# A change to a kernel

A Trainium2 kernel in raw Bass. Each change is traced through the code before it is run; then its result is given, and at the end why.

## The inputs

From the reference program:

~~~python
kernel_name = 'mk_prb_d1_jaxref_1024_081cb2'
def setup_inputs(seed: int = 0):
    np.random.seed(seed)
    _w = jnp.asarray
    def _L0_attn_setup():
        import jax, jax.numpy as jnp
        import numpy as np
        import math
        B, T, C = (2, 2048, 1024)
        H = 16
        D = C // H
        def alibi_slopes(n_heads):
            start = 2.0 ** (-2.0 ** (-(math.log2(n_heads) - 3)))
            return jnp.asarray([start * start ** i for i in range(n_heads)], dtype=jnp.float32)
        key = jax.random.key(seed)
        ks = jax.random.split(key, 6)
        x = jax.random.normal(ks[0], (B, T, C), dtype=jnp.float32)
        W_attn = jax.random.normal(ks[1], (C, 3 * C), dtype=jnp.float32) * 0.02
        b_attn = jnp.zeros((3 * C,), dtype=jnp.float32)
        W_proj = jax.random.normal(ks[2], (C, C), dtype=jnp.float32) * 0.02
        b_proj = jnp.zeros((C,), dtype=jnp.float32)
        temperature = jnp.ones((1,), dtype=jnp.float32) * 2.0
        return {'x': x, 'W_attn': W_attn, 'b_attn': b_attn, 'W_proj': W_proj, 'b_proj': b_proj, 'temperature': temperature}
    _L0_attn_in = _L0_attn_setup()
    def _L0_ffn_setup():
        import jax, jax.numpy as jnp
        import numpy as np
        DIM = 1024
        HIDDEN = 3072
        SCALE = 1.0 / 127.0
        def _dequant(w_int, dtype):
            return w_int.astype(dtype) * jnp.asarray(SCALE, dtype)
        key = jax.random.key(seed)
        k_x, k_g, k_u, k_d = jax.random.split(key, 4)
        x = jax.random.normal(k_x, (4, 2048, DIM), dtype=jnp.float32)
        w_gate = jax.random.randint(k_g, (HIDDEN, DIM), -127, 128, dtype=jnp.int32)
        w_up = jax.random.randint(k_u, (HIDDEN, DIM), -127, 128, dtype=jnp.int32)
        w_down = jax.random.randint(k_d, (DIM, HIDDEN), -127, 128, dtype=jnp.int32)
        return {'x': x, 'w_gate': w_gate, 'w_up': w_up, 'w_down': w_down}
    _L0_ffn_in = _L0_ffn_setup()
    _d = {
        "L0_attn_x": _L0_attn_in["x"],
        "L0_attn_W_attn": _L0_attn_in["W_attn"],
        "L0_attn_b_attn": _L0_attn_in["b_attn"],
        "L0_attn_W_proj": _L0_attn_in["W_proj"],
        "L0_attn_b_proj": _L0_attn_in["b_proj"],
        "L0_attn_temperature": _L0_attn_in["temperature"],
        "L0_ffn_w_gate": _L0_ffn_in["w_gate"],
        "L0_ffn_w_up": _L0_ffn_in["w_up"],
        "L0_ffn_w_down": _L0_ffn_in["w_down"],
    }
    _x0 = _d["L0_attn_x"]
    _d["L0_attn_x"] = jax.random.normal(jax.random.fold_in(jax.random.key(seed), 1), (8, 2048, 1024), dtype=_x0.dtype)
    del _x0
    return _d
~~~

## The kernel

This version passes the check below. Parts that the changes do not touch are left out, as marked.

~~~python
import contextlib
import math
import numpy as np
import ml_dtypes
import concourse.bass as bass
import concourse.mybir as mybir
from concourse.bass_utils import run_bass_kernel_spmd
from concourse.alu_op_type import AluOpType
F32 = mybir.dt.float32
BF16 = mybir.dt.bfloat16
I32 = mybir.dt.int32
AF = mybir.ActivationFunctionType
AX = mybir.AxisListType
BF = ml_dtypes.bfloat16
C = 1024
H = 16
HID = 3072
DC = C // 128
HCN = HID // 128
HCP = HCN // 2
# ... lines 21 to 36 stand in the diff
NT = 16
# ... lines 38 to 79 stand in the diff
    total = NF_ATT * 16 * 216
    lo, hi = -10000.0, 10000.0
    for _ in range(60):
# ... lines 83 to 87 left out
    done, out = 0.0, []
# ... lines 89 to 93 left out
FM = gate_up_plan()
GU = [("g", 0)]
for _f in range(1, NF):
# ... lines 97 to 105 stand in the diff
        return [(0, 0), (1, 0)]
    at = [(i - 1, 0)] if 3 <= i <= NT else []
    if 11 <= i <= NT:
# ... lines 109 to 117 left out
        for tt, half in v_at(i):
# ... lines 119 to 131 left out
def ended(k, what):
    m0 = FM[k - 1] if k else 0
    return [GU[m // 8][1] for m in range(m0, FM[k]) if m % 8 == 7 and GU[m // 8][0] == what]
# ... lines 135 to 152 stand in the diff
    def din(name, shape, dt):
        return nc.dram_tensor(name, shape, dt, kind="ExternalInput").ap()
    xin = din("xin", [T, C], F32)
    wqk_r = din("wqk_r", [NHP, 128, 2048], F32)
# ... lines 157 to 164 left out
    wd_r = din("wd_r", [HCP, 128, 2048], I32)
# ... lines 166 to 169 left out
    st = contextlib.ExitStack()
    with st:
        E = st.enter_context
        sem = {s: E(nc.semaphore(s)) for s in SEMS}
        def sb(stack, name, shape, dt):
            return stack.enter_context(nc.sbuf_tensor(name, shape, dt))
        ident_s = sb(st, "ident_s", [128, 128], BF16)
        bqk_s = sb(st, "bqk_s", [128, 16], F32)
        bv_s = sb(st, "bv_s", [128, DC], F32)
        bv127_s = sb(st, "bv127_s", [128, DC], F32)
        temp_s = sb(st, "temp_s", [128, 1], F32)
        t8_s = sb(st, "t8_s", [128, 1], F32)
        cvec_s = sb(st, "cvec_s", [128, 1], F32)
        eps_s = sb(st, "eps_s", [128, 1], F32)
        junk_s = sb(st, "junk_s", [128, 2], F32)
        invs_s = sb(st, "invs_s", [128, NHP], F32)
        cv8_s = sb(st, "cv8_s", [128, NHP], F32)
        cbq_s = sb(st, "cbq_s", [128, NHP], F32)
        cm = sb(st, "cm", [128, 12], F32)
        rc = sb(st, "rc", [128, 8], F32)
# ... lines 190 to 200 left out
        gh_s = [sb(st, f"gh_s{i}", [128, 512], BF16) for i in range(2)]
        hst = [sb(st, f"hst{i}", [128, 512], BF16) for i in range(4)]
# ... lines 203 to 211 stand in the diff
        wqk_b = [sb(st, f"wqk_b{i}", [128, 2048], BF16) for i in range(2)]
        qst, kst = [None, None], [None, None]
        qst[0] = sb(st, "qst0", [128, T], BF16)
        kst[0] = sb(st, "kst0", [128, T], BF16)
        ramp = sb(st, "ramp", [128, T], F32)
        qst[1] = sb(st, "qst1", [128, T], BF16)
        kst[1] = sb(st, "kst1", [128, T], BF16)
        with contextlib.ExitStack() as first:
            xstage = [sb(first, f"xstage{i}", [128, C], F32) for i in range(4)]
            wv_f = [sb(first, f"wv_f{i}", [128, 1024], F32) for i in range(4)]
            wv_b = sb(first, "wv_b", [128, DC * C], BF16)
            xn_st = [sb(first, f"xn_st{i}", [128, C], BF16) for i in range(4)]
# ... lines 224 to 239 stand in the diff
            ps_r = s4.enter_context(nc.psum_tensor("ps_r", [128, 1536], F32))
        with contextlib.ExitStack() as s5:
            ps_dn = s5.enter_context(nc.psum_tensor("ps_dn", [128, 4096], F32))
        block = E(nc.Block())
        slope = _slopes()
        hb = [hb0, hb1]
        xT3 = xnT.rearrange("p (d t) -> p d t", d=DC)
        VY5 = VY.rearrange("p (s t j d) -> p s t j d", s=NHP + 1, t=NT, j=2)
        def ring(*what):
# ... lines 249 to 267 stand in the diff
                if c >= 4:
                    e.wait_ge(sem["a_cv"], c - 3)
                e.dma_start(out=wv_f[c % 4][:, :], in_=wv_r[c, :, :]).then_inc(sem[f"l_wv{c % 4}"], 16)
            def turn(n, r, blocks):
                _, _, b0, _ = row(n, r)
                e.dma_start_transpose(
                    out=pt[n % 3][:, b0 * 128:(b0 + blocks) * 128].rearrange("p (k q) -> p k q", q=128),
                    in_=pr[n % 3][:, b0 * 128:(b0 + blocks) * 128]).then_inc(
                        sem[f"l_t{'abs'[r]}{n % 3}"], 16)
            def store_h(f):
                hc, tb = gu_of(f)
                e.wait_ge(sem["v_h"], f + 1)
# ... lines 280 to 283 left out
                    e.wait_ge(sem["g_lw" if (t - 3) % 2 == 0 else "a_lw"], (t - 3) // 2 + 1)
# ... lines 285 to 294 left out
            load_x(2)
            for c in range(2, 4):
# ... lines 297 to 349 stand in the diff
            e.wait_ge(sem["s_h3"], 16 * HCN)
            while t < NLATE:
                load_late(t)
                if t == HCP - NEARLY:
                    e.dma_start(out=bias_b[:, :], in_=bproj[:, :].broadcast_to([128, C])).then_inc(
# ... lines 355 to 359 left out
            for tb in range(2, NTB):
                e.wait_ge(sem[f"s_h{tb}"], 16 * HCN)
                e.wait_ge(sem["p_d"], 4 * (tb - 1))
# ... lines 363 to 398 stand in the diff
                    c = t + NEARLY
                    e.tensor_copy(wdres[:, c * 2048:(c + 1) * 2048], late_i[t % 3][:, :]).then_inc(
                        sem["g_lw"], 1)
# ... lines 402 to 404 left out
                        sem["g_lw"], 1)
            def silu(f):
                e.wait_ge(sem["a_th"], f + 1)
                e.tensor_scalar(th_s[f % 2][:, :], th_s[f % 2][:, :], 1.0, 1.0, AluOpType.add,
                                AluOpType.mult).then_inc(sem["g_th"], 1)
                e.wait_ge(sem["g_th"], f + 1)
                e.wait_ge(sem["a_g"], f + 1)
                if f >= 2:
                    e.wait_ge(sem["v_h"], f - 1)
                e.tensor_tensor(gs_s[f % 2][:, :], th_s[f % 2][:, :], gh_s[f % 2][:, :],
                                AluOpType.mult).then_inc(sem["g_s"], 1)
            e.memset(VY.rearrange("p (s g d) -> p s g d", s=NHP + 1, d=VW)[:, 1:, :, 64:65], 1.0).then_inc(
                sem["g_set"], 1)
            e.iota(ramp[:, :], [[1, T]], base=-T, channel_multiplier=0,
                   allow_small_or_imprecise_dtypes=True).then_inc(sem["g_set"], 1)
# ... lines 420 to 467 stand in the diff
            while t < NLATE:
                convert_late(t)
                t += 2
            e.wait_ge(sem["g_gu"], 2 * HCN)
# ... lines 472 to 474 left out
                    e.wait_ge(sem["v_out"], 2 * (tt - 1))
# ... lines 476 to 480 left out
                                    AluOpType.add).then_inc(sem["g_xr"], 1)
            e.wait_ge(sem["l_xr1"], 16 * (NT // 2))
            e.tensor_tensor(xres[1][:, :], xres[1][:, :], bias_b[:, :], AluOpType.add).then_inc(sem["g_xr"], 1)
        @block.vector
        def _(e):
            e.memset(eps_s[:, :], 1e-5).then_inc(sem["v_t"], 1)
            def stats(i):
                b = i % 4
                e.wait_ge(sem[f"l_x{b}"], 16 * (i // 4 + 1))
                for k in range(2):
                    e.bn_stats(st6[b][:, 6 * k:6 * k + 6], xstage[b][:, k * 512:(k + 1) * 512]).then_inc(
# ... lines 492 to 566 stand in the diff
                e.scalar_tensor_tensor(hst[f % 4][:, :], ring("u", f), 1.0 / 127.0, gs_s[f % 2][:, :],
                                       AluOpType.mult, AluOpType.mult).then_inc(sem["v_h"], 1)
# ... lines 569 to 576 stand in the diff
                gate_times_up(f)
            for tt in range(NT):
                e.wait_ge(sem["g_xr"], tt + 1)
# ... lines 580 to 590 left out
                                           AluOpType.mult, AluOpType.add).then_inc(sem["v_out"], 1)
        @block.scalar
        def _(e):
            def evac_qk(p, u):
                tc = u // 2
                e.wait_ge(sem["p_qk"], 8 * p + u + 1)
                if p == 0 and u == 0:
                    e.wait_ge(sem["v_cbq"], 3)
# ... lines 599 to 607 left out
                    e.wait_ge(sem["g_s"], f - 1)
# ... lines 609 to 628 left out
                e.wait_ge(sem["v_ln"], 4 * i + 3 - (1 if i > 2 else 0))
                e.activation(sd[b][:, :], mv[b][:, 1:2], AF.Sqrt, bias=eps_s[:, :]).then_inc(sem["a_sd"], 1)
            def turned_x(i):
                e.wait_ge(sem["p_xT"], i + 1)
# ... lines 633 to 635 left out
            e.dma_start(out=ident_s[:, :], in_=ident[:, :]).then_inc(sem["l_id"], 16)
# ... lines 637 to 639 left out
                e.dma_start(out=dst, in_=src).then_inc(sem["l_const"], 16)
            e.wait_ge(sem["v_t"], 1)
# ... lines 642 to 651 left out
            for i in range(3, NT + 4):
                if i < NT:
                    deviation(i)
                for tt, half in v_at(i - 2):
                    e.wait_ge(sem["p_v"], V_ORDER["v", tt, half] + 1)
                    if tt == 0 and half == 0:
                        e.wait_ge(sem["g_set"], 1)
                    e.activation(VY5[:, 1 + half * 4:5 + half * 4, tt, :, 0:64],
                                 ring("v", tt, half).rearrange("p (s j d) -> p s j d", j=2, d=64),
                                 AF.Copy).then_inc(sem["a_v"], 1)
                if qk0_at(i - 2) is not None:
                    evac_qk(0, 2 * qk0_at(i - 2))
                    evac_qk(0, 2 * qk0_at(i - 2) + 1)
                if i <= NT:
# ... lines 666 to 683 stand in the diff
                e.wait_ge(sem[f"l_yt{p % 2}"], 16 * (p // 2 + 1))
# ... lines 685 to 710 stand in the diff
                    e.wait_ge(sem["v_out"], 2 * tt + 2)
                    e.dma_start(out=out_d[tt * 128:(tt + 1) * 128, :], in_=outsb[tt % 2][:, :]).then_inc(
# ... lines 713 to 715 left out
                    e.wait_ge(sem["v_out"], 2 * tt + half + 1)
# ... lines 717 to 722 left out
        def _(e):
# ... lines 724 to 735 left out
                    e.wait_ge(sem["v_h"], of[0] + 1)
# ... lines 737 to 745 left out
                mm.then_inc(sem["p_qk"], 1)
            def gate_up(m0, m1):
                for m in range(m0, m1):
                    s, dc = divmod(m, 8)
                    what, f = GU[s]
                    hc, tb = gu_of(f)
                    if dc == 0:
                        bank_free(what, f)
                        if what == "g":
                            e.wait_ge(sem["g_gu"], 2 * hc + 2)
                    w = wubuf[hc % 2] if what == "u" else wgbuf[hc % 2]
                    mm = e.matmul(ring(what, f), w[:, dc * 128:(dc + 1) * 128],
                                  xnT[:, dc * T + tb * 512:dc * T + tb * 512 + 512],
                                  start=(dc == 0), stop=(dc == DC - 1))
# ... lines 760 to 766 stand in the diff
                    mm = e.matmul(ps_s[:, i % 2 * 1024 + dc * 128:i % 2 * 1024 + dc * 128 + 128],
                                  xn_st[i % 4][:, dc * 128:(dc + 1) * 128], ident_s[:, :],
                                  start=(dc % 4 == 0), stop=(dc % 4 == 3))
                mm.then_inc(sem["p_xT"], 1)
            def value(tt, half):
# ... lines 772 to 774 left out
                for dc in range(DC):
                    if tt == 0 and dc % 2 == 0:
                        e.wait_ge(sem["a_cv"], half * 4 + dc // 2 + 1)
                    mm = e.matmul(ps, xnT[:, dc * T + tt * 128:dc * T + (tt + 1) * 128],
                                  wv_b[:, half * 4096 + dc * 512:half * 4096 + dc * 512 + 512],
                                  start=(dc == 0), stop=(dc == DC - 1))
                mm.then_inc(sem["p_v"], 1)
            e.wait_ge(sem["l_id"], 16)
            for i in range(NT + 2):
# ... lines 784 to 787 left out
                if qk0_at(i) is not None:
                    if i == 5:
                        e.wait_ge(sem["a_cq"], 1)
                    q_or_k(0, 2 * qk0_at(i))
                    q_or_k(0, 2 * qk0_at(i) + 1)
# ... lines 793 to 816 stand in the diff
                    e.wait_ge(sem["a_v"], 2 * NT)
# ... lines 818 to 825 stand in the diff
                mid = m0 + (FM[k] - m0 + 1) // 2
                if k < NSB:
                    score_batch(k)
# ... lines 829 to 835 stand in the diff
                    weighted(n, r)
                gate_up(mid, FM[k])
            gate_up(NF_ATT * 16, NF * 16)
            def down(tt, hc, half):
                tb, ts = divmod(tt, 4)
                r0 = tt % 4 * 1024 + half * 512
                return e.matmul(ps_dn[:, r0:r0 + 512], hb[tb % 2][:, hc * 512 + ts * 128:hc * 512 + ts * 128 + 128],
                                wdres[:, hc * 1024 + half * 512:hc * 1024 + half * 512 + 512],
# ... lines 844 to 862 stand in the diff
                        e.wait_ge(sem["a_lw"], (c - NEARLY) // 2 + 1)
                if hc == HCN - 2:
# ... lines 865 to 870 stand in the diff
                if tt == 0:
                    e.wait_ge(sem["a_yb"], NHP)
                    e.wait_ge(sem["g_lw"], (NLATE + 1) // 2)
                    e.wait_ge(sem["a_lw"], NLATE // 2)
                if tt >= 4:
                    e.wait_ge(sem["v_out"], 2 * (tt - 3))
                    if ts == 0:
                        e.wait_ge(sem[f"l_hb{tb % 2}"], 16 * (tb // 2 + 1))
                if tt == NT - 1:
                    for half in range(2):
                        for hc in range(HCN):
                            down(tt, hc, half)
                        for p in range(NHP):
                            mm = project(tt, p, half)
# ... lines 885 to 933 left out
    T = int(L0_attn_x.shape[1])
# ... lines 935 to 948 left out
~~~

## The check

Each version is built for the chip and then run in the instruction-level simulator with its race detector on. The run must end, and the outputs must be finite and agree with the reference within bounds. A version can fail by a data race, a semaphore race, a deadlock, NaN or inf, wrong values, a read of memory that it has not written, or a refusal by the build. The simulator fills memory that was never written with NaN and refuses most reads of bytes that still belong to an earlier tile.

## Change 1, to the kernel above

~~~diff
--- before.py
+++ after.py
@@ -21,16 +21,18 @@
 NHP = H // 2
 VW = 65
 VS = 16 * 2 * VW
-NU = 8 * NHP
+UNITS = [(14 - j, j) for j in range(7)] + [(15,), (7,)]
+NUP = len(UNITS)
+NU = NUP * NHP
 LAG = 3
-NF_ATT = 88
+NF_ATT = 92
 SEMS = (
-    "l_id", "l_const", "l_x0", "l_x1", "l_x2", "l_x3", "l_wv0", "l_wv1", "l_wv2", "l_wv3", "l_wq", "l_st",
+    "l_id", "l_const", "l_x0", "l_x1", "l_x2", "l_x3", "l_wv0", "l_wv1", "l_wv2", "l_wv3", "l_wq", "l_st", "l_sf",
     "l_bp", "l_lw0", "l_lw1", "l_lw2", "s_h0", "s_h1", "s_h2", "s_h3",
     "l_ta0", "l_ta1", "l_ta2", "l_tb0", "l_tb1", "l_tb2", "l_ts0", "l_ts1", "l_ts2", "l_yt0", "l_yt1",
     "l_hb0", "l_hb1", "l_hc", "l_xr0", "l_xr1", "s_out0", "s_out1",
-    "g_set", "g_th", "g_s", "g_gu", "g_wq", "g_wd", "g_lw", "g_xr",
-    "v_t", "v_cbq", "v_ln", "v_xn", "v_mx", "v_rc", "v_y", "v_h", "v_out",
+    "g_set", "g_xn", "g_th", "g_s", "g_gu", "g_wq", "g_wd", "g_lw", "g_xr",
+    "v_t", "v_cbq", "v_ln", "v_mx", "v_rc", "v_y", "v_h", "v_out",
     "a_sd", "a_xe", "a_cv", "a_cq", "a_v", "a_k", "a_e", "a_th", "a_g", "a_yb", "a_lw", "a_t",
     "p_xT", "p_v", "p_qk", "p_s", "p_av", "p_g", "p_u", "p_d", "p_dl",
 )
@@ -38,42 +40,65 @@
 NTB = 4
 NF = NTB * HCN
 def unit_of(n):
-    p, x = divmod(n, 8)
-    return p, x, x if p % 2 == 0 else 7 - x
-def y_block(p, tt):
-    j = tt if tt < 8 else 15 - tt
-    x = j if p % 2 == 0 else 7 - j
-    return 2 * x + (1 if tt < 8 else 0)
-def batch_of(k):
-    n, b = divmod(k, 3)
-    j = unit_of(n)[2]
-    if b == 0:
-        return n, 15 - j, 0, 1024
-    if b == 1:
-        return n, 15 - j, 1024, (8 - j) * 128
-    return n, j, 0, (j + 1) * 128
-NSB = 3 * NU
-NST = 3 * (NU + LAG)
+    p, x = divmod(n, NUP)
+    return p, x, UNITS[x]
+def y_at(x):
+    return sum(len(rows) for rows in UNITS[:x])
+def y_block(tt):
+    return [i for rows in UNITS for i in rows].index(tt)
+def batches_of(x):
+    rows = UNITS[x]
+    if rows == (15,):
+        return [[(0, 0, 1024)], [(0, 1024, 1024)]]
+    if rows == (7,):
+        return [[(0, 0, 1024)]]
+    i, j = rows
+    return [[(0, 0, 1024)], [(0, 1024, (i - 7) * 128), (1, 0, (j + 1) * 128)]]
+STEPS = [(n, b) for n in range(NU) for b in range(len(batches_of(n % NUP)))]
+NSB = len(STEPS)
+STEPS += [(n, b) for n in range(NU, NU + LAG) for b in range(2)]
+NST = len(STEPS)
+def last_of(k):
+    return k + 1 == NST or STEPS[k + 1][0] != STEPS[k][0]
+SUMS = [(k, seg, g) for k in range(NSB) for seg in range(len(batches_of(STEPS[k][0] % NUP)[STEPS[k][1]]))
+        for g in range(2)]
+SUM_AT = {what: o for o, what in enumerate(SUMS)}
+ROW_AT = {}
+for _k, _seg, _g in SUMS:
+    _n, _b = STEPS[_k]
+    ROW_AT[_n, 2 * batches_of(_n % NUP)[_b][_seg][0] + _g] = SUM_AT[_k, _seg, _g]
+EXPS = [(n, r) for n in range(NU) for r in range(2 * len(UNITS[n % NUP]))]
+EXP_AT = {what: o for o, what in enumerate(EXPS)}
+FIRST_OF = {n: k for k, (n, b) in reversed(list(enumerate(STEPS)))}
+def sums_before(k):
+    return SUM_AT[k, 0, 0] if k < NSB else len(SUMS)
+def turns(kind, n):
+    if kind != "s":
+        return 16 * (n // 3 + 1)
+    return 16 * sum(1 for m in range(n % 3, n + 1, 3) if len(UNITS[m % NUP]) == 2)
 def rows_at(k):
-    n, b = divmod(k, 3)
+    n, b = STEPS[k]
     n -= LAG
-    if n < 0 or n >= NU:
+    if n < 0:
         return []
-    return [[(n, 0)], [(n, 1), (n, 2), (n, 3)], []][b]
+    rows = [(n, r) for r in range(2 * len(UNITS[n % NUP]))]
+    if b == 0 and not last_of(k):
+        return rows[:1]
+    return rows[1:] if b else rows
 def qk_at(k):
-    n, b = divmod(k, 3)
-    p, x, _ = unit_of(n)
-    return (p + 1, x) if b == 0 and n < NU - 8 else None
+    n, b = STEPS[k]
+    p, x = divmod(n, NUP)
+    return (p + 1, x) if b == 0 and x < 8 and p < NHP - 1 else None
 def gate_up_plan():
     room = []
     for k in range(NST):
+        n, b = STEPS[k]
         if k < NSB:
-            t = 2 * (295 + 1.06 * batch_of(k)[3])
+            t = sum(2 * (295 + 1.06 * w) for _, _, w in batches_of(n % NUP)[b])
         else:
-            t = 1500.0
-        for n, r in rows_at(k):
-            j = unit_of(n)[2]
-            t -= 30 * ((16 - j) if r < 2 else (j + 1))
+            t = 4500.0
+        for m, r in rows_at(k):
+            t -= 30 * (UNITS[m % NUP][r // 2] + 1)
         if qk_at(k) is not None:
             t -= 8 * 216
         room.append(t)
@@ -97,9 +122,9 @@
     GU += [("g", _f), ("u", _f - 1)]
 GU.append(("u", NF - 1))
 def gu_of(f):
-    if f < NF_ATT:
+    if f < NF - 8:
         return f // 4, f % 4
-    f -= NF_ATT
+    f -= NF - 8
     return HCN - 2 + f % 4 // 2, f // 4 * 2 + f % 2
 def v_at(i):
     if i == 1:
@@ -135,18 +160,19 @@
 def ended_late(what):
     return [GU[m // 8][1] for m in range(NF_ATT * 16, NF * 16) if m % 8 == 7 and GU[m // 8][0] == what]
 def extra_loads():
-    out = {}
+    items = {}
     for p in range(2, NHP):
-        f = FM[24 * (p - 2)] // 16 + 1 if p > 2 else 6
-        f = f + (2 - f) % 4
-        out[f] = ("q", p)
-    f = FM[24 * 7] // 16 + 1
-    f = f + (2 - f) % 4
+        f = FM[FIRST_OF[NUP * (p - 2)]] // 16 + 1
+        f += (1 - f) % 4
+        items[f], items[f + 2] = ("q", p, 0), ("q", p, 1)
+    f = FM[FIRST_OF[NUP * (NHP - 1)]] // 16 + 1
+    f += (1 - f) % 2
     for c in range(3):
-        out[f + 4 * c] = ("d", c)
-    return out
+        items[f + 4 * c], items[f + 4 * c + 2] = ("d", c, 0), ("d", c, 1)
+    return items
 EXTRA = extra_loads()
-NEARLY = sum(1 for what in EXTRA.values() if what[0] == "d")
+EXTRAS = [("q", 1, 0), ("q", 1, 1)] + [EXTRA[f] for f in sorted(EXTRA)]
+NEARLY = sum(1 for what in EXTRAS if what[0] == "d") // 2
 NLATE = HCP - NEARLY + 4
 def build_program(T):
     nc = bass.Bass("TRN2", target_bir_lowering=False)
@@ -203,9 +229,10 @@
         VY = sb(st, "VY", [128, (NHP + 1) * VS], BF16)
         with contextlib.ExitStack() as late:
             xres = [sb(late, f"xres{i}", [128, C], F32) for i in range(2)]
+        stage_i = sb(st, "stage_i", [128, 2048], I32)
         with contextlib.ExitStack() as other:
-            stage_i = sb(other, "stage_i", [128, 2048], I32)
-        stage_f = sb(st, "stage_f", [128, 2048], F32)
+            stage_d = sb(other, "stage_d", [128, 1024], I32)
+        stage_f = sb(st, "stage_f", [128, 1024], F32)
         ysb = [sb(st, f"ysb{i}", [128, T], BF16) for i in range(2)]
         with contextlib.ExitStack() as late:
             wdres = sb(late, "wdres", [128, HCP * 2048], BF16)
@@ -224,16 +251,17 @@
             st6 = [sb(first, f"st6_{i}", [128, 12], F32) for i in range(4)]
             mv = [sb(first, f"mv{i}", [128, 2], F32) for i in range(4)]
             sd = [sb(first, f"sd{i}", [128, 1], F32) for i in range(4)]
+            wq_f = sb(first, "wq_f", [128, 2048], F32)
             rs = [sb(first, f"rs{i}", [128, 1], F32) for i in range(4)]
-        sc = sb(st, "sc", [128, 2 * 17 * 128], F32)
+        sc = sb(st, "sc", [128, 2 * 16 * 128], F32)
         with contextlib.ExitStack() as late:
             late_i = [sb(late, f"late_i{i}", [128, 2048], I32) for i in range(3)]
         with contextlib.ExitStack() as late:
             late_f = [sb(late, f"late_f{i}", [128, 2048], F32) for i in range(3)]
-        pr = [sb(st, f"pr{i}", [128, 34 * 128], BF16) for i in range(3)]
+        pr = [sb(st, f"pr{i}", [128, 32 * 128], BF16) for i in range(3)]
         with contextlib.ExitStack() as late:
             hb0 = sb(late, "hb0", [128, HCN * 512], BF16)
-        pt = [sb(st, f"pt{i}", [128, 34 * 128], BF16) for i in range(3)]
+        pt = [sb(st, f"pt{i}", [128, 32 * 128], BF16) for i in range(3)]
         with contextlib.ExitStack() as s4:
             ps_s = s4.enter_context(nc.psum_tensor("ps_s", [128, 2048], F32))
             ps_y = s4.enter_context(nc.psum_tensor("ps_y", [128, 512], F32))
@@ -249,19 +277,20 @@
             b = PLACE[what] % 3
             return ps_r[:, b * 512:(b + 1) * 512]
         def row(n, r):
-            p, _, j = unit_of(n)
-            long, short = 16 - j, j + 1
-            return ((15 - j, 2 * p, 0, long), (15 - j, 2 * p + 1, long, long),
-                    (j, 2 * p, 2 * long, short), (j, 2 * p + 1, 2 * long + short, short))[r]
+            p, _, rows = unit_of(n)
+            long = rows[0] + 1
+            if r < 2:
+                return rows[0], 2 * p + r, r * long, long
+            short = rows[1] + 1
+            return rows[1], 2 * p + r - 2, 2 * long + (r - 2) * short, short
         def scores(n, r, c0, w):
-            long = 16 - unit_of(n)[2]
-            o = r % 2 * 17 * 128 + (long * 128 if r >= 2 else 0) + c0
+            o = r % 2 * 16 * 128 + ((unit_of(n)[2][0] + 1) * 128 if r >= 2 else 0) + c0
             return sc[:, o:o + w]
         @block.sync
         def _(e):
             def load_x(i):
                 if i >= 4:
-                    e.wait_ge(sem["v_xn"], i - 3)
+                    e.wait_ge(sem["g_xn"], i - 3)
                 e.dma_start(out=xstage[i % 4][:, :], in_=xin[i * 128:(i + 1) * 128, :]).then_inc(
                     sem[f"l_x{i % 4}"], 16)
             def load_wv(c):
@@ -297,53 +326,53 @@
                 load_wv(c)
             for i in range(3, 6):
                 load_x(i)
-            e.dma_start(out=stage_f[:, :], in_=wqk_r[0, :, :]).then_inc(sem["l_wq"], 16)
+            e.dma_start(out=wq_f[:, :], in_=wqk_r[0, :, :]).then_inc(sem["l_wq"], 16)
             for i in range(6, 11):
                 load_x(i)
             for c in range(4, 8):
                 load_wv(c)
             for i in range(11, NT):
                 load_x(i)
+            def turn_y(p):
+                e.wait_ge(sem["v_y"], NUP * (p + 1))
+                e.dma_start_transpose(out=VY[:, p * VS:p * VS + T].rearrange("p (k q) -> p k q", q=128),
+                                      in_=ysb[p % 2][:, :]).then_inc(sem[f"l_yt{p % 2}"], 16)
             for k in range(NST):
-                if k < NSB and k % 3 == 1:
-                    n = k // 3
+                n, b = STEPS[k]
+                if k < NSB and last_of(k):
                     if n >= 3:
                         e.wait_ge(sem["p_av"], n - 2)
                     for r in range(2):
-                        e.wait_ge(sem["a_e"], 4 * n + r + 1)
+                        e.wait_ge(sem["a_e"], EXP_AT[n, r] + 1)
                         turn(n, r, row(n, r)[3])
-                if k < NSB and k % 3 == 2:
-                    n = k // 3
-                    e.wait_ge(sem["a_e"], 4 * n + 4)
-                    turn(n, 2, 2 * row(n, 2)[3])
+                    if len(unit_of(n)[2]) == 2:
+                        e.wait_ge(sem["a_e"], EXP_AT[n, 3] + 1)
+                        turn(n, 2, 2 * row(n, 2)[3])
                 for f in ended(k, "u"):
                     store_h(f)
-                n = k // 3 - LAG
-                if k % 3 == 1 and n >= 0 and n % 8 == 7:
-                    p = n // 8
-                    e.wait_ge(sem["v_y"], n + 1)
-                    e.dma_start_transpose(out=VY[:, p * VS:p * VS + T].rearrange("p (k q) -> p k q", q=128),
-                                          in_=ysb[p % 2][:, :]).then_inc(sem[f"l_yt{p % 2}"], 16)
+                if b == 0 and n > LAG and (n - LAG) % NUP == 0:
+                    turn_y((n - LAG) // NUP - 1)
                 if k == NSB + 2:
-                    e.wait_ge(sem["v_mx"], 2 * NSB)
-                    e.wait_ge(sem["a_e"], 4 * NU)
-                    for n in range(NU - 3, NU):
+                    e.wait_ge(sem["v_mx"], len(SUMS))
+                    e.wait_ge(sem["a_e"], len(EXPS))
+                    for t in range(3):
                         for x in "abs":
-                            e.wait_ge(sem[f"l_t{x}{n % 3}"], 16 * (n // 3 + 1))
-                    for t in range(3):
+                            e.wait_ge(sem[f"l_t{x}{t}"], turns(x, NU - 3 + t))
                         load_late(t)
+            stored = sum(1 for k in range(NST) for f in ended(k, "u") if gu_of(f)[1] == 0)
             e.wait_ge(sem["p_av"], NU)
-            e.wait_ge(sem["s_h0"], 16 * (HCN - 2))
+            e.wait_ge(sem["s_h0"], 16 * stored)
             e.dma_start(out=hb0[:, 0:(HCN - 2) * 512], in_=h_sc[0, :, 0:(HCN - 2) * 512]).then_inc(
                 sem["l_hc"], 16)
+            turn_y(NHP - 1)
             t = 3
             for f in ended_late("u"):
                 store_h(f)
-                if f == NF_ATT + 3:
+                if f == NF - 5:
                     e.wait_ge(sem["s_h0"], 16 * HCN)
                     e.dma_start(out=hb0[:, (HCN - 2) * 512:], in_=h_sc[0, :, (HCN - 2) * 512:]).then_inc(
                         sem["l_hb0"], 16)
-                if f > NF_ATT and t < HCP - NEARLY:
+                if f >= NF - 3:
                     load_late(t)
                     t += 1
             e.wait_ge(sem["s_h2"], 16 * HCN)
@@ -363,36 +392,43 @@
                 e.dma_start(out=hb[tb % 2][:, :], in_=h_sc[tb, :, :]).then_inc(sem[f"l_hb{tb % 2}"], 16)
         @block.gpsimd
         def _(e):
-            staged = {"n": 0}
             def load_gu(h):
                 if h >= 1:
                     e.wait_ge(sem["g_gu"], 2 * h)
                 e.dma_start(out=stage_i[:, 0:1024], in_=wg_r[h, :, :]).then_inc(sem["l_st"], 16)
                 e.dma_start(out=stage_i[:, 1024:2048], in_=wu_r[h, :, :]).then_inc(sem["l_st"], 16)
-                staged["n"] += 32
             def convert_gu(h):
-                e.wait_ge(sem["l_st"], staged["n"])
+                e.wait_ge(sem["l_st"], 32 * (h + 1))
                 if h >= 2:
                     e.wait_ge(sem["p_u"], 4 * (h - 1))
                 e.tensor_copy(wgbuf[h % 2][:, :], stage_i[:, 0:1024]).then_inc(sem["g_gu"], 1)
                 e.tensor_copy(wubuf[h % 2][:, :], stage_i[:, 1024:2048]).then_inc(sem["g_gu"], 1)
-            def load_wq(p):
-                e.dma_start(out=stage_f[:, :], in_=wqk_r[p, :, :]).then_inc(sem["l_st"], 16)
-                staged["n"] += 16
-            def convert_wq(p):
-                e.wait_ge(sem["l_st"], staged["n"])
-                if p >= 2:
-                    e.wait_ge(sem["p_qk"], 8 * (p - 1))
-                e.tensor_copy(wqk_b[p % 2][:, :], stage_f[:, :]).then_inc(sem["g_wq"], 1)
-            def load_wd(c):
-                e.dma_start(out=stage_i[:, :], in_=wd_r[c, :, :]).then_inc(sem["l_st"], 16)
-                staged["n"] += 16
-            def convert_wd(c):
-                e.wait_ge(sem["l_st"], staged["n"])
-                e.wait_ge(sem["p_qk"], 8 * NHP)
-                if c >= 2:
-                    e.wait_ge(sem["p_s"], 2 * (NSB - 24))
-                e.tensor_copy(wdres[:, c * 2048:(c + 1) * 2048], stage_i[:, :]).then_inc(sem["g_wd"], 1)
+            def load_extra(o):
+                kind, c, half = EXTRAS[o]
+                if o >= 1:
+                    e.wait_ge(sem["g_wq"], min(o, 2 * (NHP - 1)))
+                if o > 2 * (NHP - 1):
+                    e.wait_ge(sem["g_wd"], o - 2 * (NHP - 1))
+                if kind == "q":
+                    e.dma_start(out=stage_f[:, :], in_=wqk_r[c, :, half * 1024:(half + 1) * 1024]).then_inc(
+                        sem["l_sf"], 16)
+                else:
+                    e.dma_start(out=stage_d[:, :], in_=wd_r[c, :, half * 1024:(half + 1) * 1024]).then_inc(
+                        sem["l_sf"], 16)
+            def convert_extra(o):
+                kind, c, half = EXTRAS[o]
+                e.wait_ge(sem["l_sf"], 16 * (o + 1))
+                if kind == "q":
+                    if c >= 2:
+                        e.wait_ge(sem["p_qk"], 8 * (c - 1))
+                    e.tensor_copy(wqk_b[c % 2][:, half * 1024:(half + 1) * 1024], stage_f[:, :]).then_inc(
+                        sem["g_wq"], 1)
+                else:
+                    e.wait_ge(sem["p_qk"], 8 * NHP)
+                    if c >= 2:
+                        e.wait_ge(sem["p_s"], sums_before(FIRST_OF[NUP * (NHP - 1)]))
+                    e.tensor_copy(wdres[:, c * 2048 + half * 1024:c * 2048 + (half + 1) * 1024],
+                                  stage_d[:, :]).then_inc(sem["g_wd"], 1)
             def convert_late(t):
                 e.wait_ge(sem[f"l_lw{t % 3}"], 16 * (t // 3 + 1))
                 if t < HCP - NEARLY:
@@ -420,48 +456,43 @@
             e.wait_ge(sem["g_set"], 2)
             e.affine_select(ramp[:, T - 128:T], ramp[:, T - 128:T], [[-1, 128]], AluOpType.is_ge, -1e38, base=0,
                             channel_multiplier=1).then_inc(sem["g_set"], 1)
-            e.wait_ge(sem["v_xn"], NT - 3)
-            e.wait_ge(sem["a_cq"], 1)
-            load_gu(0)
+            for i in range(NT):
+                b = i % 4
+                e.wait_ge(sem["v_ln"], 4 * i + 4 + (3 if 2 <= i < NT - 1 else 0))
+                if i >= 4:
+                    e.wait_ge(sem["p_xT"], i - 3)
+                e.tensor_scalar(xn_st[b][:, :], xstage[b][:, :], mv[b][:, 0:1], rs[b][:, :],
+                                AluOpType.subtract, AluOpType.mult).then_inc(sem["g_xn"], 1)
+                if i == NT - 4:
+                    load_gu(0)
+            load_extra(0)
             convert_gu(0)
             load_gu(1)
+            convert_extra(0)
+            load_extra(1)
             convert_gu(1)
-            e.wait_ge(sem["g_gu"], 4)
-            load_wq(1)
-            convert_wq(1)
-            e.wait_ge(sem["g_wq"], 1)
             load_gu(2)
+            convert_extra(1)
+            load_extra(2)
             def gate_and_loads(f):
                 silu(f)
                 h, x = divmod(f, 4)
                 if x == 0 and 2 <= h + 1 < HCN:
                     convert_gu(h + 1)
-                    e.wait_ge(sem["g_gu"], 2 * (h + 2))
-                    if f + 2 in EXTRA:
-                        kind, c = EXTRA[f + 2]
-                        if kind == "q":
-                            load_wq(c)
-                        else:
-                            load_wd(c)
-                    elif h + 2 < HCN:
+                    if h + 2 < HCN:
                         load_gu(h + 2)
                 if f in EXTRA:
-                    kind, c = EXTRA[f]
-                    if kind == "q":
-                        convert_wq(c)
-                        e.wait_ge(sem["g_wq"], c)
-                    else:
-                        convert_wd(c)
-                        e.wait_ge(sem["g_wd"], c + 1)
-                    if h + 2 < HCN:
-                        load_gu(h + 2)
+                    o = EXTRAS.index(EXTRA[f])
+                    convert_extra(o)
+                    if o + 1 < len(EXTRAS):
+                        load_extra(o + 1)
             for k in range(NST):
                 for f in ended(k, "g"):
                     gate_and_loads(f)
             t = 0
             for f in ended_late("g"):
                 gate_and_loads(f)
-                if f == NF_ATT + max(t, 1):
+                if f in (NF - 3, NF - 2):
                     convert_late(t)
                     t += 2
             e.wait_ge(sem["v_h"], NF)
@@ -492,75 +523,76 @@
                         sem["v_ln"], 1)
                 e.wait_ge(sem["v_ln"], 4 * i + 2 - (1 if i > 2 else 0))
                 e.bn_aggr(mv[b][:, :], st6[b][:, :]).then_inc(sem["v_ln"], 1)
-            def normed(i):
+            def inverse(i):
                 b = i % 4
                 e.wait_ge(sem["a_sd"], i + 1)
                 e.reciprocal(rs[b][:, :], sd[b][:, :]).then_inc(sem["v_ln"], 1)
-                e.wait_ge(sem["v_ln"], 4 * i + 4 + (3 if 2 <= i < NT - 1 else 0))
-                if i >= 4:
-                    e.wait_ge(sem["p_xT"], i - 3)
-                e.tensor_scalar(xn_st[b][:, :], xstage[b][:, :], mv[b][:, 0:1], rs[b][:, :],
-                                AluOpType.subtract, AluOpType.mult).then_inc(sem["v_xn"], 1)
             for i in range(2):
                 stats(i)
-                normed(i)
-            e.wait_ge(sem["l_const"], 16 * 4)
-            e.tensor_scalar(t8_s[:, :], temp_s[:, :], 8.0, None, AluOpType.mult).then_inc(sem["v_t"], 1)
-            e.wait_ge(sem["v_t"], 2)
-            e.reciprocal(cvec_s[:, :], t8_s[:, :]).then_inc(sem["v_t"], 1)
-            e.wait_ge(sem["v_t"], 3)
-            e.tensor_scalar(cv8_s[:, :], invs_s[:, :], cvec_s[:, :], None, AluOpType.mult).then_inc(
-                sem["v_cbq"], 1)
-            e.wait_ge(sem["v_cbq"], 1)
-            e.tensor_tensor(cbq_s[:, :], bqk_s[:, 0:NHP], cv8_s[:, :], AluOpType.mult).then_inc(
-                sem["v_cbq"], 1)
-            e.tensor_scalar(bv127_s[:, :], bv_s[:, :], 127.0, None, AluOpType.mult).then_inc(
-                sem["v_cbq"], 1)
+                inverse(i)
             for i in range(2, NT + 1):
                 if i < NT:
                     stats(i)
                 if i > 2:
-                    normed(i - 1)
+                    inverse(i - 1)
+                if i == 5:
+                    e.wait_ge(sem["l_const"], 16 * 4)
+                    e.tensor_scalar(t8_s[:, :], temp_s[:, :], 8.0, None, AluOpType.mult).then_inc(sem["v_t"], 1)
+                    e.wait_ge(sem["v_t"], 2)
+                    e.reciprocal(cvec_s[:, :], t8_s[:, :]).then_inc(sem["v_t"], 1)
+                    e.wait_ge(sem["v_t"], 3)
+                    e.tensor_scalar(cv8_s[:, :], invs_s[:, :], cvec_s[:, :], None, AluOpType.mult).then_inc(
+                        sem["v_cbq"], 1)
+                    e.wait_ge(sem["v_cbq"], 1)
+                    e.tensor_tensor(cbq_s[:, :], bqk_s[:, 0:NHP], cv8_s[:, :], AluOpType.mult).then_inc(
+                        sem["v_cbq"], 1)
+                    e.tensor_scalar(bv127_s[:, :], bv_s[:, :], 127.0, None, AluOpType.mult).then_inc(
+                        sem["v_cbq"], 1)
             def biased(k):
-                n, i, c0, w = batch_of(k)
-                p, _, j = unit_of(n)
-                b = k % 3
-                wide = (i + 1) * 128
-                for g in range(2):
-                    e.wait_ge(sem["p_s"], 2 * k + g + 1)
-                    if k == 0:
-                        e.wait_ge(sem["g_set"], 3)
-                        e.wait_ge(sem["p_v"], 2 * NT)
-                    if n and b < 2:
-                        e.wait_ge(sem["a_e"], 4 * (n - 1) + 2 * b + g + 1)
-                    at = n % 2 * 6 + 2 * b + g
-                    start = 3.0e38
-                    if b == 1:
-                        e.wait_ge(sem["v_mx"], 2 * (k - 1) + g + 1)
-                        start = cm[:, at - 2:at - 1]
-                    e.tensor_tensor_reduce(scores(n, g + (2 if b == 2 else 0), c0, w),
-                                           ps_s[:, g * 1024:g * 1024 + w],
-                                           ramp[:, T - wide + c0:T - wide + c0 + w], -slope[2 * p + g], start,
-                                           AluOpType.add, AluOpType.min, cm[:, at:at + 1]).then_inc(
-                                               sem["v_mx"], 1)
+                n, b = STEPS[k]
+                p, x, rows = unit_of(n)
+                o = 0
+                for seg, (at, c0, w) in enumerate(batches_of(x)[b]):
+                    wide = (rows[at] + 1) * 128
+                    for g in range(2):
+                        s = SUM_AT[k, seg, g]
+                        col = n % 2 * 6 + s - SUM_AT[FIRST_OF[n], 0, 0]
+                        e.wait_ge(sem["p_s"], s + 1)
+                        if s == 0:
+                            e.wait_ge(sem["g_set"], 3)
+                            e.wait_ge(sem["p_v"], 2 * NT)
+                        if n:
+                            before = 2 * len(unit_of(n - 1)[2])
+                            e.wait_ge(sem["a_e"], EXP_AT[n - 1, g if b == 0 else before - 2 + g] + 1)
+                        start = 3.0e38
+                        if c0:
+                            e.wait_ge(sem["v_mx"], s - 1)
+                            start = cm[:, col - 2:col - 1]
+                        e.tensor_tensor_reduce(scores(n, g + 2 * at, c0, w),
+                                               ps_s[:, g * 1024 + o:g * 1024 + o + w],
+                                               ramp[:, T - wide + c0:T - wide + c0 + w], -slope[2 * p + g], start,
+                                               AluOpType.add, AluOpType.min, cm[:, col:col + 1]).then_inc(
+                                                   sem["v_mx"], 1)
+                    o += w
             def normalised(n):
-                p, x, _ = unit_of(n)
+                p, x, rows = unit_of(n)
                 par = n % 2
-                y3 = ps_y[:, 0:4 * VW].rearrange("p (i d) -> p i d", d=VW)
+                ni = 2 * len(rows)
+                y3 = ps_y[:, 0:ni * VW].rearrange("p (i d) -> p i d", d=VW)
                 e.wait_ge(sem["p_av"], n + 1)
-                e.reciprocal(rc[:, par * 4:par * 4 + 4].unsqueeze(2), y3[:, :, 64:65]).then_inc(sem["v_rc"], 1)
+                e.reciprocal(rc[:, par * 4:par * 4 + ni].unsqueeze(2), y3[:, :, 64:65]).then_inc(sem["v_rc"], 1)
                 e.wait_ge(sem["v_rc"], n + 1)
                 if p >= 2 and x == 0:
                     e.wait_ge(sem[f"l_yt{p % 2}"], 16 * (p // 2))
                 e.scalar_tensor_tensor(
-                    ysb[p % 2][:, x * 256:(x + 1) * 256].rearrange("p (i d) -> p i d", d=64),
+                    ysb[p % 2][:, y_at(x) * 128:y_at(x) * 128 + ni * 64].rearrange("p (i d) -> p i d", d=64),
                     y3[:, :, 0:64], 127.0,
-                    rc[:, par * 4:par * 4 + 4].unsqueeze(2).broadcast_to([128, 4, 64]),
+                    rc[:, par * 4:par * 4 + ni].unsqueeze(2).broadcast_to([128, ni, 64]),
                     AluOpType.mult, AluOpType.mult).then_inc(sem["v_y"], 1)
             def gate_times_up(f):
                 e.wait_ge(sem["g_s"], f + 1)
                 e.wait_ge(sem["p_u"], f + 1)
-                if f >= NF_ATT + 4:
+                if f >= NF - 4:
                     e.wait_ge(sem[f"s_h{gu_of(f - 4)[1]}"], 16 * HCN)
                 elif f >= 4:
                     e.wait_ge(sem[f"s_h{f % 4}"], 16 * (f // 4))
@@ -569,8 +601,9 @@
             for k in range(NST):
                 if k < NSB:
                     biased(k)
-                if k % 3 == 1 and k // 3 >= LAG:
-                    normalised(k // 3 - LAG)
+                n, _ = STEPS[k]
+                if last_of(k) and n >= LAG:
+                    normalised(n - LAG)
                 for f in ended(k, "u"):
                     gate_times_up(f)
             for f in ended_late("u"):
@@ -666,18 +699,20 @@
                     turned_x(i - 1)
                 if i == 4:
                     e.wait_ge(sem["l_wq"], 16)
-                    e.activation(wqk_b[0][:, :], stage_f[:, :], AF.Copy).then_inc(sem["a_cq"], 1)
+                    e.activation(wqk_b[0][:, :], wq_f[:, :], AF.Copy).then_inc(sem["a_cq"], 1)
                 if 8 <= i < 12:
                     convert_wv(i - 4)
                 if i == NT:
                     e.activation(junk_s[:, 1:2], eps_s[:, :], AF.Tanh).then_inc(sem["a_t"], 1)
             def weights(n, r):
                 _, _, b0, blocks = row(n, r)
-                at = n % 2 * 6 + 2 + r
-                e.wait_ge(sem["v_mx"], 6 * n + r + 3)
+                s = ROW_AT[n, r]
+                at = n % 2 * 6 + s - SUM_AT[FIRST_OF[n], 0, 0]
+                e.wait_ge(sem["v_mx"], s + 1)
                 if r == 0 and n >= 3:
                     for x in "abs":
-                        e.wait_ge(sem[f"l_t{x}{n % 3}"], 16 * (n // 3))
+                        if turns(x, n - 3):
+                            e.wait_ge(sem[f"l_t{x}{n % 3}"], turns(x, n - 3))
                 e.activation(pr[n % 3][:, b0 * 128:(b0 + blocks) * 128], scores(n, r, 0, blocks * 128), AF.Exp,
                              bias=cm[:, at:at + 1], scale=-1.0).then_inc(sem["a_e"], 1)
             def value_bias(p):
@@ -685,26 +720,30 @@
                 e.activation(VY[:, p * VS:p * VS + T], VY[:, p * VS:p * VS + T], AF.Identity,
                              bias=bv127_s[:, p:p + 1]).then_inc(sem["a_yb"], 1)
             for k in range(NST):
-                if k < NSB and qk_at(k) is not None:
+                n, b = STEPS[k]
+                if b == 0 and 1 <= n <= NU:
+                    for r in range(2, 2 * len(unit_of(n - 1)[2])):
+                        weights(n - 1, r)
+                if qk_at(k) is not None:
                     evac_qk(*qk_at(k))
                 for f in ended(k, "g"):
                     tanh_gate(f)
-                if k < NSB and k % 3:
+                if k < NSB and last_of(k):
                     for r in range(2):
-                        weights(k // 3, r + (0 if k % 3 == 1 else 2))
-                n = k // 3 - LAG - 2
-                if k % 3 == 0 and n >= 0 and n % 8 == 7:
-                    value_bias(n // 8)
+                        weights(n, r)
+                if b == 0 and n < NU and n >= NUP + LAG + 4 and (n - LAG - 4) % NUP == 0:
+                    value_bias((n - LAG - 4) // NUP - 1)
             t = 1
             for f in ended_late("g"):
                 tanh_gate(f)
-                if f == NF_ATT + t:
+                if f == NF - 3:
                     convert_late(t)
                     t += 2
-            value_bias(NHP - 1)
             e.wait_ge(sem["v_h"], NF)
             while t < NLATE:
                 convert_late(t)
+                if t == 5:
+                    value_bias(NHP - 1)
                 t += 2
             for tt in range(NT):
                 if tt < NT - 1:
@@ -760,7 +799,7 @@
                     if dc == DC - 1:
                         mm.then_inc(sem["p_" + what], 1)
             def turn_x(i):
-                e.wait_ge(sem["v_xn"], i + 1)
+                e.wait_ge(sem["g_xn"], i + 1)
                 if i >= 2:
                     e.wait_ge(sem["a_xe"], i - 1)
                 for dc in range(DC):
@@ -793,24 +832,31 @@
             e.wait_ge(sem["a_k"], 2 * NTB)
             e.wait_ge(sem["a_xe"], NT)
             def score_batch(k):
-                n, i, c0, w = batch_of(k)
-                p = n // 8
+                n, b = STEPS[k]
+                p, x, rows = unit_of(n)
                 if k:
-                    e.wait_ge(sem["v_mx"], 2 * k)
-                if n % 8 == 0 and k % 3 == 0 and p:
+                    e.wait_ge(sem["v_mx"], sums_before(k))
+                if x == 0 and b == 0 and p:
                     e.wait_ge(sem["a_k"], 8 + 8 * p)
-                for o in range(0, w, 512):
-                    wo = min(512, w - o)
-                    for g in range(2):
-                        mm = e.matmul(ps_s[:, g * 1024 + o:g * 1024 + o + wo],
-                                      qst[p % 2][64 * g:64 * g + 64, i * 128:(i + 1) * 128],
-                                      kst[p % 2][64 * g:64 * g + 64, c0 + o:c0 + o + wo], start=True, stop=True)
-                        if o + wo == w:
-                            mm.then_inc(sem["p_s"], 1)
+                o = 0
+                for at, c0, w in batches_of(x)[b]:
+                    done = 0
+                    while done < w:
+                        wo = min(w - done, 512 - o % 512)
+                        for g in range(2):
+                            mm = e.matmul(ps_s[:, g * 1024 + o:g * 1024 + o + wo],
+                                          qst[p % 2][64 * g:64 * g + 64, rows[at] * 128:(rows[at] + 1) * 128],
+                                          kst[p % 2][64 * g:64 * g + 64, c0 + done:c0 + done + wo],
+                                          start=True, stop=True)
+                            if done + wo == w:
+                                mm.then_inc(sem["p_s"], 1)
+                        o += wo
+                        done += wo
             def weighted(n, r):
                 i, h, b0, blocks = row(n, r)
+                last = 2 * len(unit_of(n)[2]) - 1
                 if r < 3:
-                    e.wait_ge(sem[f"l_t{'abs'[r]}{n % 3}"], 16 * (n // 3 + 1))
+                    e.wait_ge(sem[f"l_t{'abs'[r]}{n % 3}"], turns("abs"[r], n))
                 if r == 0 and n:
                     e.wait_ge(sem["v_y"], n)
                 if r == 0 and n == 0:
@@ -818,8 +864,8 @@
                 for kt in range(blocks):
                     mm = e.matmul(ps_y[:, r * VW:(r + 1) * VW], pt[n % 3][:, (b0 + kt) * 128:(b0 + kt + 1) * 128],
                                   VY5[:, h // 2 + 1, kt, h % 2, :], start=(r == 0 and kt == 0),
-                                  stop=(r == 3 and kt == blocks - 1))
-                if r == 3:
+                                  stop=(r == last and kt == blocks - 1))
+                if r == last:
                     mm.then_inc(sem["p_av"], 1)
             for k in range(NST):
                 m0 = FM[k - 1] if k else 0
@@ -829,7 +875,7 @@
                     if qk_at(k) is not None:
                         p, u = qk_at(k)
                         if u == 0:
-                            e.wait_ge(sem["g_wq"], p)
+                            e.wait_ge(sem["g_wq"], 2 * p)
                         q_or_k(p, u)
                 gate_up(m0, mid)
                 for n, r in rows_at(k):
@@ -844,19 +890,17 @@
                                 start=(hc == 0), stop=False)
             def project(tt, p, half):
                 r0 = tt % 4 * 1024 + half * 512
-                b = y_block(p, tt)
+                b = y_block(tt)
                 return e.matmul(ps_dn[:, r0:r0 + 512], VY[:, p * VS + b * 128:p * VS + b * 128 + 128],
                                 wpj_b[:, p * C + half * 512:p * C + half * 512 + 512],
                                 start=False, stop=(p == NHP - 1))
-            e.wait_ge(sem["v_y"], NU)
-            e.wait_ge(sem["v_mx"], 2 * NSB)
+            e.wait_ge(sem["v_mx"], len(SUMS))
             e.wait_ge(sem["l_hc"], 16)
-            e.wait_ge(sem["v_h"], NF)
             for hc in range(HCN):
                 if hc % 2 == 0:
                     c = hc // 2
                     if c < NEARLY:
-                        e.wait_ge(sem["g_wd"], c + 1)
+                        e.wait_ge(sem["g_wd"], 2 * (c + 1))
                     elif (c - NEARLY) % 2 == 0:
                         e.wait_ge(sem["g_lw"], (c - NEARLY) // 2 + 1)
                     else:
@@ -865,6 +909,11 @@
                     e.wait_ge(sem["l_hb0"], 16)
                 for tt in range(4):
                     for half in range(2):
+                        if hc == 0 and tt == 2:
+                            if half == 0:
+                                e.wait_ge(sem["v_y"], NU)
+                            else:
+                                e.wait_ge(sem["v_h"], NF)
                         down(tt, hc, half)
             for tt in range(NT):
                 tb, ts = divmod(tt, 4)
~~~

### Trace

1. The diff, hunk by hunk.
 - Constants: `UNITS` has nine units per head pair; NUP=9, NU=72, NF_ATT=92. Semaphores `l_sf` and `g_xn` are added and `v_xn` is removed.
 - Plan: `batches_of`, `STEPS`, `SUMS`, `EXPS`, `turns`, `rows_at`, `qk_at`, `gate_up_plan`.
 - `gu_of` now splits at NF-8. `extra_loads` yields half-size items.
 - SBUF: `stage_i` stands alone, `stage_d` aliases `stage_f`, `wq_f` is added, `sc`/`pr`/`pt` shrink.
 - `row` and `scores`: new offsets.
 - Sync: loads, `turn`, `turn_y`, the tail.
 - GpSimd: normalises x into `xn_st`; `load_extra`/`convert_extra`.
 - Vector: `inverse`, constants at i==5, `biased` by segment, `normalised`, `gate_times_up`.
 - Scalar: `wq_f`, `weights`, `value_bias`.
 - Tensor: `score_batch` by segment, `weighted`, `project`, the waits before `down`.

2. Shapes. A pair unit (14-j, j) has 15-j and j+1 blocks, 16 together; (15,) has 16 and (7,) has 8. Two heads need at most 32 blocks, the size of `pr` and `pt`. Batch 1 of a pair is (7-j)+(j+1)=8 blocks, 1024 columns. STEPS: 17 per pair, NSB=136, NST=142. Sums per unit are 6, 4 or 2, so `cm` columns stay within 0..5 of each parity. All fit.

3. Space. `stage_f` plus `stage_i` grow by 4096 B; `sc` shrinks by 1024, `pr` and `pt` by 1536 each: net 0. `first` now holds 16384+16384+16384+8192+8192 B plus small tensors, a few hundred bytes beyond the 65536 of `sc`+`pr`+`pt`. The peak thus rises a few hundred bytes over the old one; the full total needs lines left out.

4. GpSimd normalisation. Is `mv` or `rs` complete when read? Vector's counts: i=0 gives 4, i=1 gives 8, stats(2) 11, stats(3) 14, inverse(2) 15. The wait for i=2 is 4*2+4+3=15; i=14 needs 63; i=15 needs 64. Each matches. `mv[b]` reuse: stats(4) waits for `l_x0`, whose load waits `g_xn` 1, so the reader is finished. `xn_st` reuse waits `p_xT` i-3. All operands are in SBUF.

5. Constants at i==5. `evac_qk` waits `v_cbq` 3. Vector reaches i==5 after inverse(4), which needs Scalar's deviation(4); Scalar's first evac comes at its i=7 or so, as Tensor's guard `if i == 5` suggests. No cycle appears.

6. Staging. `load_extra(o)` waits `g_wq` min(o,14), then `g_wd` o-14, so one load at a time owns the aliased `stage_f`/`stage_d`. There are 2+12=14 q items. `convert_extra` for c=2 waits `p_qk` 8, reached in the prologue; pair p waits 8(p-1), which pair p-2's projection meets one pair earlier. Tensor waits `g_wq` 2p. `l_st` is waited at 32(h+1), with both loads issued only after earlier converts. `wdres` chunks 0 and 1 lie after `p_qk` 64, chunk 2 after the scores of pair 6.

7. `wq_f` and the other `first` bytes: `biased` at s==0 waits `p_v` 2*NT, which follows every transpose of `xn_st`; `sc`, `pr` and `pt` writers follow that sum. The aliasing is ordered.

8. `sc` reuse. Batch 0 of unit n writes columns 0..1023 of half g after exp (n-1, g); the earlier long row is at least 8 blocks, so nothing else is hit. Batch 1 waits for the last exp of that half. Scalar emits rows 2 and 3 of n-1 first at unit n's opening step, ahead of `evac_qk`, so Vector is not blocked by it. `start` for c0=1024 reads col-2 after `v_mx` s-1, which counts sum s-2.

9. Transposes and y. `turns("s", n)` counts only two-row units: x=7 and x=8 add none, as in Sync's issue. `pr[n%3]` waits unit n-3's turns, `pt[n%3]` waits `p_av` n-2. `turn_y(p)` at n=9(p+1)+3 waits `v_y` 9(p+1), made in earlier steps. `y_block` flattens UNITS just as `y_at` does.

10. FFN tail. Slots run g0,(g1,u0),...; 184 slots end with g92, u90. f=88 and f=90 are tb 0, so `stored` comes to 24 and f=91 then loads the last part. `gate_times_up(92)` waits for all of `s_h0`, last store f=90. f=93 needs f=91 stored; Sync reaches it after `turn_y(7)`, whose `v_y` 72 Vector has already given. Late loads 3, 4, 5 at f=93..95 wait for converts 0, 1, 2, placed at 93, 93, 94. No loop closes.

11. Final banks. `ps_dn` tt 0 and 1 use `ps_s` banks after all `v_mx`; tt=2 half 0 is `ps_y` after `v_y` NU; half 1 begins `ps_r` after `v_h` NF. Each is ordered.

12. `score_batch`, batch 1. Could a sum read a bank that Tensor is still writing? Unit 0 (j=0): segments (0,1024,896) and (1,0,128). Columns 0..511 are written for g0 and g1, then 512..895, where `if done + wo == w:` increments `p_s` for s=2 and s=3. Without another wait, segment 1 starts at o=896: `wo = min(128, 512 - 384)` = 128, into columns 896..1023 of g0. These lie in the same 2 KiB bank as 512..895.

13. Vector's s=2 starts at `e.wait_ge(sem["p_s"], s + 1)` = 3 and reads `ps_s[:, 0:896]`. The only `v_mx` wait in `score_batch` is `sums_before(k)` at the batch's start, so nothing orders this read against segment 1's write. Bytes are disjoint, but bank 1 and all 128 partitions are shared. The g1 half repeats this with s=3.

14. Middle trip, j=4: segment 0 is 384 columns, segment 1 starts at 384 with wo=128 in bank 0, where the read begins. j=3 splits exactly at 512 and is clean. So six of the seven pair units per head pair are exposed.

15. Did the earlier form have this? It put one row in a batch, signalled g after the last chunk of that half's banks, and held the next batch for `v_mx` 2k. Its g halves are separate banks. The exposure is new.

16. The Trainium skill's PSUM page says a TensorE write and a VectorE read in one bank and quadrant at once collide even at disjoint columns. Segment 1's `start=True` clears only written bits, leaving segment 0's data, so values are not spoiled by that flag.

17. Weighing. Steps 2 to 11 closed on the printed lines. The one open place is step 12: Tensor's second-segment write beside Vector's first-segment read, unordered from the first batch 1 onward. The instructions are unordered on every schedule; if conflicts are judged by bytes alone it would go unseen. The forecast is a PSUM bank conflict.

Verdict before the run: it fails with a data race (chance of passing: 36 in 100).

### Result

The version failed with a data race.

~~~text
PsumBankConflict: PSUM bank conflict (core 0): DVE READ(ps_s) and the earlier PE WRITE(ps_s) both use PSUM bank 1, partitions 0-31, and nothing orders them: the earlier instruction is PE instruction #471 and engine DVE is only synchronized with PE instructions through #469.
Prior Instruction I-5997 :  PE Matmult out=[dt.float32@ps_s_set+896:[[2048, 128], [1, 128]]] in=[dt.bfloat16@kst0_set:[[2048, 64], [1, 128]], dt.bfloat16@qst0_set:[[2048, 64], [1, 128]]] start_tensor_calc=True stop_tensor_calc=True tile_size=(64, 128) tile_position=(0, 0)  update:S[p_s]++1
Current Instruction I-1921 : DVE TENSOR_TENSOR_REDUCE_ADD_MIN out=[dt.float32@sc_set+1024:[[4096, 128], [1, 896]], dt.float32@cm_set+2:[[12, 128], [1, 1]]] in=[dt.float32@ps_s_set:[[2048, 128], [1, 896]], dt.float32@ramp_set+1152:[[2048, 128], [1, 896]], dt.float32@cm_set:[[12, 128], [1, 1]], -0.7071067690849304] isa_opcode=174 verify=True op_name=TENSOR_TENSOR_REDUCE_ADD_MIN rd1_en=True subdim=0 shape=CustomDveShape.TTSS imm2=0.0 row=1 perf_max=0 stateful=False 
~~~

## Trying a fix

Steps 12 and 13 found this fault: PE #471 is the `ps_s_set+896` write, DVE's 896-column read is sum 2, and its wait for `p_s` 3 reaches PE only through #469. The read must follow its half's last segment; delaying only that wait keeps the batch shape.

~~~diff
--- before.py
+++ after.py
@@ -558,5 +558,5 @@
                         s = SUM_AT[k, seg, g]
                         col = n % 2 * 6 + s - SUM_AT[FIRST_OF[n], 0, 0]
-                        e.wait_ge(sem["p_s"], s + 1)
+                        e.wait_ge(sem["p_s"], SUM_AT[k, len(batches_of(x)[b]) - 1, g] + 1)
                         if s == 0:
                             e.wait_ge(sem["g_set"], 3)
~~~

In unit 0's batch 1 the waits become 5, 6, 5, 6, so each half is read only after its last write; the other half lies in other banks. Single-segment batches keep their counts. Tensor needs no sum between segments, so no cycle arises, and no space changes. The remaining risk is a later fault, in the staging, the tail or left-out bank waits, that this early stop hid; the printed counts there agree. Chance of passing: 77 in 100.

The patched version passed the check.

The run confirms that waiting for the half's last segment cures the bank fault and that no later fault was hidden, in the simulator; the patched version was not run on a chip. It gives up the overlap of Vector's first-segment read with Tensor's second segment. For j=3 that order is not needed, and for j=4 to 6 the wait also covers a chunk in the next bank. Nor must the read come last, as the text before the run says: holding segment 1 back until the read of segment 0 is done would order the two as well. No other printed place needs the mend.

## Why change 1 failed

The Trainium skill's page "PSUM — Partial Sum Buffer" has the chip's rule: a TensorE write and a VectorE read of one bank × quadrant at once raise an error even at disjoint columns; the message names such a pair, in one bank and the same partitions, and says that nothing orders them. Before the change a batch held one row, so each half was signalled once, after its last matmul, and `v_mx` held back the next batch. On a chip the two would collide if they overlapped in time (not run).

The trace in hindsight. The forecast was right, and steps 12 and 13 decided it. Step 14's six of seven recounts correctly: segment 0 is 896, 768, 640, 512, 384, 256 or 128 columns, and of these only 512 ends on a bank boundary.

Step 1's "stands alone" holds for `stage_i` only against `stage_f`: `xres` is closed just before `stage_i` is allocated and so takes the same bytes. Step 5 rested on a guess at Scalar's order ("at its i=7 or so"), and steps 3 and 10 partly on left-out lines. The patched version keeps the code of those steps and passes, so in the simulator the space, the constants at `i == 5` and the late loads hold. Step 17's doubt whether conflicts are judged by bytes alone is settled: the check goes by bank.

To carry over. When a change packs several separately signalled segments into one PSUM region, check whether a segment boundary falls inside a 2 KiB bank; if it does, the read of the first segment must be ordered against the next segment's writes to that bank in the same quadrants, after them or before them, though the columns are disjoint.
